# Row-number buffers for the gathers and scatters of the expert stage on the GPSIMD queue

A Trainium2 kernel in raw Bass, reviewed for correctness before it was run.

## The reference

~~~python
import numpy as np
import jax
import jax.numpy as jnp
def _softmax(x, axis=-1):
    return jax.nn.softmax(x, axis=axis)
def _gelu(x):
    return jax.nn.gelu(x, approximate=True)
def _silu(x):
    return jax.nn.silu(x)
def _sigmoid(x):
    return jax.nn.sigmoid(x)
def _layernorm(x, axis=-1, eps=1e-05):
    m = jnp.mean(x, axis=axis, keepdims=True)
    v = jnp.var(x, axis=axis, keepdims=True)
    return (x - m) / jnp.sqrt(v + eps)
def _scatter_add(tgt, idx, src, axis=0):
    return tgt.at[idx].add(src)
def _segment_sum(src, seg, n):
    return jax.ops.segment_sum(src, seg, n)
kernel_name = 'mk_gnn_ffn_d2_gnn_r16_1f936d'
def setup_inputs(seed: int=0):
    np.random.seed(seed)
    _w = jnp.asarray
    def _rec_inputs():
        import jax
        import jax.numpy as jnp
        _gk = jax.random.key(seed)
        x = -7.329e-05 + 0.9999 * jax.random.normal(jax.random.fold_in(_gk, 1), (625, 512), jnp.float32)
        src = jax.random.randint(jax.random.fold_in(_gk, 2), (20000,), 0, 625, jnp.int32)
        dst = jax.random.randint(jax.random.fold_in(_gk, 3), (20000,), 0, 625, jnp.int32)
        _o = jnp.argsort(dst, stable=True)
        src = src[_o]
        dst = dst[_o]
        return (x, src, dst)
    x, src, dst = _rec_inputs()
    def _L0_gnn_setup():
        import jax, jax.numpy as jnp
        import numpy as np
        N_NODES = 6250
        N_EDGES = 100000
        IN_CH = 512
        HID_CH = 128
        def _gcn_conv(x, edge_index, W_conv, b_conv):
            N = x.shape[0]
            loop = jnp.arange(N, dtype=edge_index.dtype)
            row = jnp.concatenate([edge_index[0], loop])
            col = jnp.concatenate([edge_index[1], loop])
            ones = jnp.ones(row.shape[0], dtype=x.dtype)
            deg = jax.ops.segment_sum(ones, col, num_segments=N)
            deg_inv_sqrt = jnp.where(deg > 0, jax.lax.rsqrt(deg), 0.0)
            norm = deg_inv_sqrt[row] * deg_inv_sqrt[col]
            h = x @ W_conv
            msg = h[row] * norm[:, None]
            out = jax.ops.segment_sum(msg, col, num_segments=N)
            return out + b_conv
        key = jax.random.key(seed)
        k1, k2, k3, k4, k5, k6 = jax.random.split(key, 6)
        x = jax.random.normal(k1, (N_NODES, IN_CH), dtype=jnp.float32)
        edge_index = jax.random.randint(k2, (2, N_EDGES), 0, N_NODES, dtype=jnp.int64)
        W_conv = jax.random.normal(k3, (IN_CH, HID_CH), dtype=jnp.float32) / np.sqrt(IN_CH)
        b_conv = jnp.zeros((HID_CH,), dtype=jnp.float32)
        W_lin = jax.random.normal(k4, (HID_CH, IN_CH), dtype=jnp.float32) / np.sqrt(HID_CH)
        b_lin = jnp.zeros((IN_CH,), dtype=jnp.float32)
        return {'x': x, 'edge_index': edge_index, 'W_conv': W_conv, 'b_conv': b_conv, 'W_lin': W_lin, 'b_lin': b_lin}
    _L0_gnn_all = _L0_gnn_setup()
    _L0_gnn_in = {k: v for k, v in _L0_gnn_all.items() if k in ('W_conv', 'b_conv', 'W_lin', 'b_lin')}
    del _L0_gnn_all
    def _L0_ffn_setup():
        import jax, jax.numpy as jnp
        import numpy as np
        MARK_AX, OP_ADD, OP_SUB = (0, 1, 2)
        ALU_LO, ALU_HI = (16, 32)
        AX_CARRY_LO, AX_CARRY_HI = (48, 64)
        OPCODE_BASE = 80
        OUTPUT_LO, OUTPUT_HI, CARRY = (128, 144, 160)
        NIB_A, NIB_B, OP_START = (0, 1, 10)
        RESULT, CARRY_OUT = (100, 101)
        GE_POS, GE_DIM = (8, 160)
        OPC_ADD, OPC_SUB = (25, 26)
        B, S, D = (8, 256, 512)
        def _decode_nibble(x, base):
            return jnp.argmax(x[..., base:base + 16] > 0.5, axis=-1).astype(x.dtype)
        def _pipeline(h, W, b):
            for i in range(3):
                h = jnp.einsum('bspd,od->bspo', h, W[i]) + b[i]
                if i < 2:
                    h = jax.nn.relu(h)
            return h
        key = jax.random.key(seed)
        kx, k1, k2, k3, k4 = jax.random.split(key, 5)
        x_bd = jax.random.uniform(kx, (B, S, D), dtype=jnp.float32)
        Wa = jax.random.normal(k1, (3, GE_DIM, GE_DIM), dtype=jnp.float32) * 0.05
        ba = jax.random.normal(k2, (3, GE_DIM), dtype=jnp.float32) * 0.05
        Ws = jax.random.normal(k3, (3, GE_DIM, GE_DIM), dtype=jnp.float32) * 0.05
        bs = jax.random.normal(k4, (3, GE_DIM), dtype=jnp.float32) * 0.05
        return {'x_bd': x_bd, 'Wa': Wa, 'ba': ba, 'Ws': Ws, 'bs': bs}
    _L0_ffn_all = _L0_ffn_setup()
    _L0_ffn_in = {k: v for k, v in _L0_ffn_all.items() if k in ('Wa', 'ba', 'Ws', 'bs')}
    del _L0_ffn_all
    def _L1_gnn_setup():
        import jax, jax.numpy as jnp
        import numpy as np
        N_NODES = 3125
        N_EDGES = 50000
        HIDDEN = 512
        LAYERS = 3
        key = jax.random.key(seed)
        k1, k2, k3 = jax.random.split(key, 3)
        x = jax.random.normal(k1, (N_NODES, HIDDEN), dtype=jnp.float32)
        edge_index = jax.random.randint(k2, (2, N_EDGES), 0, N_NODES, dtype=jnp.int64)
        W = jax.random.normal(k3, (LAYERS, HIDDEN, HIDDEN), dtype=jnp.float32) / np.float32(np.sqrt(HIDDEN))
        b = jnp.zeros((LAYERS, HIDDEN), dtype=jnp.float32)
        return {'x': x, 'edge_index': edge_index, 'W': W, 'b': b}
    _L1_gnn_all = _L1_gnn_setup()
    _L1_gnn_in = {k: v for k, v in _L1_gnn_all.items() if k in ('W', 'b')}
    del _L1_gnn_all
    def _L1_ffn_setup():
        import jax, jax.numpy as jnp
        import numpy as np
        DIM = 512
        DEPTH = 4
        E = 2 ** DEPTH
        HID = 4 * DIM
        B, S = (8, 256)
        def _fff_forward(x, Wr, br, W1, b1, W2, b2):
            Bb, Ss, D = x.shape
            E_ = W1.shape[0]
            depth = int(np.log2(E_))
            xf = x.reshape(-1, D)
            N = xf.shape[0]
            leaf = jnp.zeros((N,), jnp.int32)
            for d in range(depth):
                off = 2 ** d - 1
                cnt = 2 ** d
                logits = xf @ Wr[off:off + cnt].T + br[off:off + cnt]
                sel = jnp.take_along_axis(logits, leaf[:, None], axis=1)[:, 0]
                leaf = leaf * 2 + (sel > 0).astype(jnp.int32)
            onehot = jax.nn.one_hot(leaf, E_, dtype=xf.dtype)
            def body(acc, params):
                w1, bb1, w2, bb2, m = params
                h = jax.nn.gelu(xf @ w1 + bb1, approximate=False)
                y = h @ w2 + bb2
                return (acc + m[:, None] * y, None)
            out, _ = jax.lax.scan(body, jnp.zeros_like(xf), (W1, b1, W2, b2, onehot.T))
            return out.reshape(Bb, Ss, D)
        key = jax.random.key(seed)
        ks = jax.random.split(key, 7)
        sc_in = 1.0 / np.sqrt(DIM)
        sc_hid = 1.0 / np.sqrt(HID)
        return {'x': jax.random.normal(ks[0], (B, S, DIM), jnp.float32), 'Wr': jax.random.normal(ks[1], (E - 1, DIM), jnp.float32) * sc_in, 'br': jax.random.normal(ks[2], (E - 1,), jnp.float32) * 0.01, 'W1': jax.random.normal(ks[3], (E, DIM, HID), jnp.float32) * sc_in, 'b1': jax.random.normal(ks[4], (E, HID), jnp.float32) * 0.01, 'W2': jax.random.normal(ks[5], (E, HID, DIM), jnp.float32) * sc_hid, 'b2': jax.random.normal(ks[6], (E, DIM), jnp.float32) * 0.01}
    _L1_ffn_all = _L1_ffn_setup()
    _L1_ffn_in = {k: v for k, v in _L1_ffn_all.items() if k in ('Wr', 'br', 'W1', 'b1', 'W2', 'b2')}
    del _L1_ffn_all
    return {'x': x, 'src': src, 'dst': dst, 'L0_gnn_W_conv': _L0_gnn_in['W_conv'], 'L0_gnn_b_conv': _L0_gnn_in['b_conv'], 'L0_gnn_W_lin': _L0_gnn_in['W_lin'], 'L0_gnn_b_lin': _L0_gnn_in['b_lin'], 'L0_ffn_Wa': _L0_ffn_in['Wa'], 'L0_ffn_ba': _L0_ffn_in['ba'], 'L0_ffn_Ws': _L0_ffn_in['Ws'], 'L0_ffn_bs': _L0_ffn_in['bs'], 'L1_gnn_W': _L1_gnn_in['W'], 'L1_gnn_b': _L1_gnn_in['b'], 'L1_ffn_Wr': _L1_ffn_in['Wr'], 'L1_ffn_br': _L1_ffn_in['br'], 'L1_ffn_W1': _L1_ffn_in['W1'], 'L1_ffn_b1': _L1_ffn_in['b1'], 'L1_ffn_W2': _L1_ffn_in['W2'], 'L1_ffn_b2': _L1_ffn_in['b2']}
def reference(x, src, dst, L0_gnn_W_conv, L0_gnn_b_conv, L0_gnn_W_lin, L0_gnn_b_lin, L0_ffn_Wa, L0_ffn_ba, L0_ffn_Ws, L0_ffn_bs, L1_gnn_W, L1_gnn_b, L1_ffn_Wr, L1_ffn_br, L1_ffn_W1, L1_ffn_b1, L1_ffn_W2, L1_ffn_b2):
    import jax
    import jax.numpy as jnp
    def _L0_gnn_ref(x, edge_index, W_conv, b_conv, W_lin, b_lin):
        import jax, jax.numpy as jnp
        import numpy as np
        N_NODES = 6250
        N_EDGES = 100000
        IN_CH = 512
        HID_CH = 128
        def _gcn_conv(x, edge_index, W_conv, b_conv):
            N = x.shape[0]
            loop = jnp.arange(N, dtype=edge_index.dtype)
            row = jnp.concatenate([edge_index[0], loop])
            col = jnp.concatenate([edge_index[1], loop])
            ones = jnp.ones(row.shape[0], dtype=x.dtype)
            deg = jax.ops.segment_sum(ones, col, num_segments=N)
            deg_inv_sqrt = jnp.where(deg > 0, jax.lax.rsqrt(deg), 0.0)
            norm = deg_inv_sqrt[row] * deg_inv_sqrt[col]
            h = x @ W_conv
            msg = h[row] * norm[:, None]
            out = jax.ops.segment_sum(msg, col, num_segments=N)
            return out + b_conv
        h = _gcn_conv(x, edge_index, W_conv, b_conv)
        return h @ W_lin + b_lin
    def _L0_ffn_ref(x_bd, Wa, ba, Ws, bs):
        import jax, jax.numpy as jnp
        import numpy as np
        MARK_AX, OP_ADD, OP_SUB = (0, 1, 2)
        ALU_LO, ALU_HI = (16, 32)
        AX_CARRY_LO, AX_CARRY_HI = (48, 64)
        OPCODE_BASE = 80
        OUTPUT_LO, OUTPUT_HI, CARRY = (128, 144, 160)
        NIB_A, NIB_B, OP_START = (0, 1, 10)
        RESULT, CARRY_OUT = (100, 101)
        GE_POS, GE_DIM = (8, 160)
        OPC_ADD, OPC_SUB = (25, 26)
        B, S, D = (8, 256, 512)
        def _decode_nibble(x, base):
            return jnp.argmax(x[..., base:base + 16] > 0.5, axis=-1).astype(x.dtype)
        def _pipeline(h, W, b):
            for i in range(3):
                h = jnp.einsum('bspd,od->bspo', h, W[i]) + b[i]
                if i < 2:
                    h = jax.nn.relu(h)
            return h
        x = x_bd
        Bsz, seq, _ = x.shape
        x_ge = jnp.zeros((Bsz, seq, GE_POS, GE_DIM), dtype=x.dtype)
        x_ge = x_ge.at[..., 0, NIB_A].set(_decode_nibble(x, ALU_LO))
        x_ge = x_ge.at[..., 1, NIB_A].set(_decode_nibble(x, ALU_HI))
        x_ge = x_ge.at[..., 0, NIB_B].set(_decode_nibble(x, AX_CARRY_LO))
        x_ge = x_ge.at[..., 1, NIB_B].set(_decode_nibble(x, AX_CARRY_HI))
        x_ge = x_ge.at[..., :, OP_START + OPC_ADD].set(x[..., OPCODE_BASE + OPC_ADD][..., None])
        x_ge = x_ge.at[..., :, OP_START + OPC_SUB].set(x[..., OPCODE_BASE + OPC_SUB][..., None])
        mark = x[..., MARK_AX] > 0.5
        m_add = mark & (x[..., OP_ADD] > 0.5)
        m_sub = mark & ~(x[..., OP_ADD] > 0.5) & (x[..., OP_SUB] > 0.5)
        active = (m_add | m_sub).astype(x.dtype)
        y_add = _pipeline(x_ge, Wa, ba)
        y_sub = _pipeline(x_ge, Ws, bs)
        y = jnp.where(m_add[..., None, None], y_add, jnp.where(m_sub[..., None, None], y_sub, x_ge))
        res_lo = jnp.clip(jnp.round(y[..., 0, RESULT]), 0, 15).astype(jnp.int32)
        res_hi = jnp.clip(jnp.round(y[..., 1, RESULT]), 0, 15).astype(jnp.int32)
        oh_lo = jax.nn.one_hot(res_lo, 16, dtype=x.dtype) * active[..., None]
        oh_hi = jax.nn.one_hot(res_hi, 16, dtype=x.dtype) * active[..., None]
        carry = (jnp.round(y[..., 1, CARRY_OUT]) > 0.5).astype(x.dtype) * active
        out = x
        out = out.at[..., OUTPUT_LO:OUTPUT_LO + 16].add(2.0 * oh_lo)
        out = out.at[..., OUTPUT_HI:OUTPUT_HI + 16].add(2.0 * oh_hi)
        out = out.at[..., CARRY].add(carry)
        return out
    def _L1_gnn_ref(x, edge_index, W, b):
        import jax, jax.numpy as jnp
        import numpy as np
        N_NODES = 3125
        N_EDGES = 50000
        HIDDEN = 512
        LAYERS = 3
        n = x.shape[0]
        loops = jnp.arange(n, dtype=edge_index.dtype)
        src = jnp.concatenate([edge_index[0], loops])
        dst = jnp.concatenate([edge_index[1], loops])
        deg = jax.ops.segment_sum(jnp.ones_like(dst, dtype=x.dtype), dst, num_segments=n)
        dis = jax.lax.rsqrt(jnp.maximum(deg, 1.0))
        norm = (dis[src] * dis[dst])[:, None]
        for l in range(W.shape[0]):
            h = x @ W[l]
            msg = h[src] * norm
            agg = jax.ops.segment_sum(msg, dst, num_segments=n) + b[l]
            x = jax.nn.relu(agg)
        return x
    def _L1_ffn_ref(x, Wr, br, W1, b1, W2, b2):
        import jax, jax.numpy as jnp
        import numpy as np
        DIM = 512
        DEPTH = 4
        E = 2 ** DEPTH
        HID = 4 * DIM
        B, S = (8, 256)
        def _fff_forward(x, Wr, br, W1, b1, W2, b2):
            Bb, Ss, D = x.shape
            E_ = W1.shape[0]
            depth = int(np.log2(E_))
            xf = x.reshape(-1, D)
            N = xf.shape[0]
            leaf = jnp.zeros((N,), jnp.int32)
            for d in range(depth):
                off = 2 ** d - 1
                cnt = 2 ** d
                logits = xf @ Wr[off:off + cnt].T + br[off:off + cnt]
                sel = jnp.take_along_axis(logits, leaf[:, None], axis=1)[:, 0]
                leaf = leaf * 2 + (sel > 0).astype(jnp.int32)
            onehot = jax.nn.one_hot(leaf, E_, dtype=xf.dtype)
            def body(acc, params):
                w1, bb1, w2, bb2, m = params
                h = jax.nn.gelu(xf @ w1 + bb1, approximate=False)
                y = h @ w2 + bb2
                return (acc + m[:, None] * y, None)
            out, _ = jax.lax.scan(body, jnp.zeros_like(xf), (W1, b1, W2, b2, onehot.T))
            return out.reshape(Bb, Ss, D)
        return _fff_forward(x, Wr, br, W1, b1, W2, b2)
    edge_index = jnp.stack([src, dst])
    x = x + _L0_gnn_ref(_layernorm(x, axis=-1), edge_index, L0_gnn_W_conv, L0_gnn_b_conv, L0_gnn_W_lin, L0_gnn_b_lin)
    x = x + _L0_ffn_ref(_layernorm(x, axis=-1)[None], L0_ffn_Wa, L0_ffn_ba, L0_ffn_Ws, L0_ffn_bs)[0]
    x = x + _L1_gnn_ref(_layernorm(x, axis=-1), edge_index, L1_gnn_W, L1_gnn_b)
    x = x + _L1_ffn_ref(_layernorm(x, axis=-1)[None], L1_ffn_Wr, L1_ffn_br, L1_ffn_W1, L1_ffn_b1, L1_ffn_W2, L1_ffn_b2)[0]
    return x
_drawn_inputs = setup_inputs
def setup_inputs(seed=0):
    import zlib
    import numpy as np
    out = dict(_drawn_inputs(seed))
    spreads = {'L0_gnn_b_conv': (0.0, 0.1), 'L0_gnn_b_lin': (0.0, 0.1), 'L1_gnn_b': (0.0, 0.1)}
    factors = {'L1_ffn_b1': 8.0, 'L1_ffn_b2': 8.0}
    for name, (base, spread) in spreads.items():
        noise = np.random.default_rng([zlib.crc32(name.encode()), seed]).standard_normal(out[name].shape)
        drawn = base * np.exp(spread * noise) if base else spread * noise
        out[name] = jnp.asarray(drawn.astype(out[name].dtype))
    for name, factor in factors.items():
        out[name] = (out[name] * factor).astype(out[name].dtype)
    return out
~~~

## The kernel before

This version failed with a data race:

~~~text
RaceCondition: Single-core race (core 0)
WRITE(C) without proper synchronization with prior op READ(C) that updates tile_out_stored0 to 128, but this WRITE only waited on tile_out_stored0 >= 112.
Prior Instruction I-512 :  PL DMACopy out=[dt.float32@out_0_set:[[256, 1250], [1, 256]]] in=[dt.float32@XT_set+1024:[[2504, 128], [1, 256]], dt.int32@C_set+921:[[3130, 128], [1, 1]], R[Pool_val_1249_510]] queue=qPoolDynamic mode=Copy oob_is_err=False cce_op=AluOpType.add single_packet=False ant_dge_precooked=False  update:S[tile_out_stored0]+=16
Current Instruction I-526 :  PL TensorCopy out=[dt.int32@C_set+921:[[3130, 128], [1, 1]]] in=[dt.int32@C_set:R[Pool_tmp_531][[3130, 128], [1, 1]]]  update:S[row_numbers_picked]++1
~~~

Parts that the change does not touch are left out, as marked.

~~~python
from contextlib import ExitStack
import numpy as np
import concourse.bass as bass
from concourse import mybir
F32 = mybir.dt.float32
BF16 = mybir.dt.bfloat16
F16 = mybir.dt.float16
I32 = mybir.dt.int32
U32 = mybir.dt.uint32
ALU = mybir.AluOpType
ACT = mybir.ActivationFunctionType
AX = mybir.AxisListType
N_NODES, DIM, N_EDGES = 625, 512, 20000
NCH = 5
NC = N_NODES // NCH
KD = DIM // 128
HALF = (N_NODES + 1) // 2
NPAD = 2 * HALF
HALVES = ((0, HALF), (HALF, N_NODES))
EPS = 1e-5
RING = 4
GROUP = RING * NC
EG = N_EDGES // GROUP
LAST = NC + 2
SW = NPAD + 2
DW = NC + 1
ACT_D = 2
GE = 160
GM, GT = 128, GE - 128
CASES = 4
NT = CASES + 1
NF = 5
RESULT = 100
NE, HID = 16, 2048
MH = HID // 128
SA, SB_ = 64, 32
ROWS = SA + SB_
FIXED = 2
MORE = (N_NODES - 1) // SA
MAX_PAIRS = NE // 2 + -(-MORE // 2)
TAB = 2 * MAX_PAIRS
ROUND = 12582912.0
EMPTY = 8192.0
def build(nc, x, src, dst, Wconv, bconv, Wlin, blin, Wa, ba, Ws, bs, Wg, bg, Wr, br, W1, b1, W2, b2, out):
    ctx = ExitStack()
    with ctx:
        ctx.enter_context(nc.allow_non_contiguous_dma(reason="small bias columns"))
        def sb(name, shape, dt=F32):
            return ctx.enter_context(nc.sbuf_tensor(name, shape, dt))
        def sem(name):
            return ctx.enter_context(nc.semaphore(name))
        w1_sb = [sb(f"w1_{b}", [128, KD, HID]) for b in range(2)]
        w2_sb = [sb(f"w2_{b}", [128, MH, DIM]) for b in range(2)]
        xs = sb("xs", [128, NCH, DIM])
        xn = sb("xn", [128, NCH, DIM])
        XT = sb("XT", [128, 4 * NPAD])
        H = sb("H", [128, NCH * DIM])
        FB = sb("FB", [128, 4 * NPAD])
        C = sb("C", [128, NCH, NPAD])
        G = sb("G", [128, KD * DIM])
        ident = sb("ident", [128, 128])
        ones = sb("ones", [128, 16])
        ones16 = sb("ones16", [128, 128], BF16)
        tri16 = sb("tri16", [128, 128], BF16)
        iota_i = XT[:, 1792:1792 + NPAD].bitcast(I32)
        rev_i = H[:, 1512:1512 + NCH * 64].bitcast(I32)
        part_i = H[:, 1840:1841].bitcast(I32)
        iota = sb("iota", [128, NPAD], F16)
        rev = sb("rev", [128, NCH, 64], F16)
        stats = sb("stats", [128, NCH, 6])
        mv = sb("mv", [128, NCH, 2])
        rstd = sb("rstd", [128, NCH])
        bconv_c = sb("bconv_c", [128, 1])
        bg_c = sb("bg_c", [128, 2, KD])
        bf_c = sb("bf_c", [128, NT])
        b3_c = sb("b3_c", [2 * CASES, 1])
        br_b = sb("br_b", [128, 15])
        wr_T = sb("wr_T", [128, KD, 32])
        dis_c = sb("dis_c", [128, NCH])
        w3_T = sb("w3_T", [128, NT, 2 * CASES])
        feat = sb("feat", [128, NCH, NF, 2])
        small = sb("small", [128, 760])
        ranges = sb("ranges", [1, 3, NCH], I32)
        npairs_t = sb("npairs_t", [1, 1], I32)
        home = small[:, 728:744]
        thr = small[:, 640:656]
        tab = small[0:1, 684:684 + TAB + 2].bitcast(I32)
        offs = small[:, 518:518 + (TAB + 2) * NCH].rearrange("p (t c) -> p t c", c=NCH)
        P = ctx.enter_context(nc.psum_tensor("P", [128, 8, 512], F32))
        x_dram = nc.dram_tensor("normed_rows", [N_NODES, DIM], F32, kind="Internal").ap()
        sqd = H[:, 1512:1512 + ACT_D * DW // 2].bitcast(BF16).rearrange("p (r n) -> p r n", r=ACT_D)
        S = H[:, 0:RING * SW // 2].bitcast(BF16).rearrange("p (r n) -> p r n", r=RING)
        D = H[:, RING * SW // 2:RING * (SW + DW) // 2].bitcast(BF16).rearrange("p (r n) -> p r n", r=RING)
        assert RING * (SW + DW) // 2 <= 1512
        loops = G[:, 0:NCH * NC].bitcast(BF16)
        ident16 = loops[0:NC, GROUP:GROUP + NC]
        wconv = H[:, 1880:1880 + DIM].rearrange("p (k n) -> p k n", k=KD)
        h0 = FB[:, 1764:1764 + NCH * 128].rearrange("p (c n) -> p c n", c=NCH)
        ei = FB[0:EG, 0:2 * GROUP].bitcast(I32).rearrange("p (s e) -> p s e", s=2)
        er = FB[0:EG, 2 * GROUP:4 * GROUP].rearrange("p (s e) -> p s e", s=2)
        ew = 2 * EG - 1
        ef = small[:, 0:2 * RING * ew].rearrange("p (s j g) -> p s j g", s=2, j=RING)
        blin_b = H[:, 640:640 + DIM]
        ct = [FB[0:NC, b * NPAD:b * NPAD + N_NODES] for b in range(2)]
        XTn = XT[:, :].rearrange("p (k n) -> p k n", k=KD)
        Hn = H[:, :].rearrange("p (c n) -> p c n", c=NCH)
        Gw = G[:, :].rearrange("p (k n) -> p k n", k=KD)
        wlin = XT[:, 0:DIM]
        wnat = XT[:, 640:640 + 5 * 128].rearrange("p (b n) -> p b n", b=5)
        wmid = sb("wmid", [128, 5, 128])
        win = G[:, 1024:1024 + 4 * GE].rearrange("p (c o) -> p c o", c=CASES)
        win_tail = G[:, 1024 + CASES * GE:1024 + CASES * (GE + GT)].rearrange("p (c o) -> p c o", c=CASES)
        fT = G[:, 0:N_NODES]
        y3T = H[0:2 * CASES, 2 * N_NODES:3 * N_NODES]
        agg0 = H[:, 0:N_NODES]
        def ffn_features(layer, t):
            if t < CASES:
                return (FB if layer else XT)[:, t * N_NODES:(t + 1) * N_NODES]
            return H[:, layer * N_NODES:(layer + 1) * N_NODES]
        def ffn_group(g):
            layer, h, t = g // (2 * NT), g // NT % 2, g % NT
            return (layer, t) + HALVES[h]
        bg2_b = FB[:, 0:DIM]
        fold = FB[:, DIM:DIM + 16]
        lgT = FB[:, 640:640 + N_NODES]
        wr_nat = XT[0:15, 1280:1280 + DIM]
        h_sb = H[:, 0:3 * DIM].rearrange("p (t n) -> p t n", t=3)
        xT = [H[:, 1536 + b * KD * SA:1536 + (b + 1) * KD * SA].rearrange("p (k s) -> p k s", k=KD) for b in range(2)]
        xTB = H[:, 2048:2048 + KD * SB_].rearrange("p (k s) -> p k s", k=KD)
        hT = FB[:, 0:MH * SA].rearrange("p (m s) -> p m s", m=MH)
        hTB = FB[:, MH * SA:MH * ROWS].rearrange("p (m s) -> p m s", m=MH)
        y_sb = [XT[:, 1024 + b * 256:1280 + b * 256] for b in range(2)]
        y_sbB = XT[:, 384:512]
        sel = XT[:, 1792:1792 + NCH * SA].rearrange("p (c s) -> p c s", c=NCH)
        x_row = XT[:, 0:256]
        x_rowB = XT[:, 256:384]
        in_tile = C[:, :, :].rearrange("p c n -> p (c n)")[:, 0:(TAB + 2) * NCH].rearrange("p (t c) -> p t c", c=NCH)
        tok_tile = C[:, :, :].rearrange("p c n -> p (c n)")[:, 160:160 + (TAB + 2) * NCH].rearrange("p (t c) -> p t c", c=NCH)
        slots = C[:, :, :].rearrange("p c n -> p (c n)")[:, 320:320 + NCH * SA].rearrange("p (c s) -> p c s", c=NCH)
        slotsB = C[:, :, :].rearrange("p c n -> p (c n)")[:, 640:640 + NCH * SB_].rearrange("p (c s) -> p c s", c=NCH)
        rows_f = C[:, :, :].rearrange("p c n -> p (c n)")[:, 800:800 + 2 * (TAB + 2)].rearrange("p (a t) -> p a t", a=2)
        rows_i = C[:, :, :].rearrange("p c n -> p (c n)")[:, 860:860 + 2 * (TAB + 2)].bitcast(I32).rearrange("p (a t) -> p a t", a=2)
        row_in, row_out = (C[:, :, :].rearrange("p c n -> p (c n)")[:, 920 + i:921 + i].bitcast(I32) for i in range(2))
        row_inB, row_outB = (C[:, :, :].rearrange("p c n -> p (c n)")[:, 922 + i:923 + i].bitcast(I32) for i in range(2))
        spos = C[:, :, :].rearrange("p c n -> p (c n)")[:, 930:930 + NCH]
        b1_nat = G[0:4 * NE, 0:DIM]
        b1T = G[:, 512:512 + NE * (MH + 1)].rearrange("p (e m) -> p e m", e=NE)
        b1T_flat = G[:, 512:512 + NE * (MH + 1)]
        bT = [G[:, 800 + b * (MH + 1):800 + (b + 1) * (MH + 1)] for b in range(2)]
        b2_rows = G[:, 1024:1024 + DIM]
        part, half_of, quarter_of, part_t = (small[:, 756 + i:757 + i] for i in range(4))
        token = small[:, 721:721 + NCH]
        def sv(at, *dims):
            n = int(np.prod(dims))
            v = small[:, at:at + n]
            names = " ".join(f"d{i}" for i in range(len(dims)))
            if len(dims) > 1:
                v = v.rearrange(f"p ({names}) -> p {names}", **{f"d{i}": d for i, d in enumerate(dims)})
            return v
        leaf = sv(150, NCH, NE)
        keys = sv(716, NCH)
        oh16 = small[:, 230:230 + NCH * NE // 2].bitcast(BF16).rearrange("p (c e) -> p c e", e=NE)
        s_edges, s_x, s_wconv, s_blin, s_cols = (sem(n) for n in ("edges_in", "x_in", "wconv_in", "blin_in", "cols_in"))
        s_wlin, s_ffnw, s_win, s_gw, s_bg2 = (sem(n) for n in ("wlin_in", "ffnw_in", "win_in", "gnnw_in", "bg2_in"))
        s_w1 = [sem(f"w1_in{b}") for b in range(2)]
        s_w2 = [[sem(f"w2_in{b}_{q}") for q in range(4)] for b in range(2)]
        s_iota, s_ident, s_rev, s_ones, s_loops, s_winz = (sem(n) for n in
            ("iota_ready", "ident_ready", "rev_ready", "ones_ready", "loops_ready", "win_cleared"))
        s_pool = sem("pool_chain")
        s_wz = sem("ffn_weights_cleared")
        s_dve = sem("dve_chain")
        s_var, s_std, s_ln = sem("var_ready"), sem("std_ready"), sem("layernorm_ready")
        s_tp, s_tpc = sem("transposed"), sem("transposed_copied")
        s_h0, s_h0c = sem("h0_ready"), sem("h0_copied")
        s_onehot, s_used = sem("onehot_ready"), sem("onehot_used")
        s_er, s_mm, s_ecol, s_mmrow, s_range = (sem(n) for n in ("edge_floats", "group_min_max", "edge_columns", "min_max_rows", "ranges_ready"))
        s_near, s_dhot, s_go = sem("square_distances"), sem("target_onehot_ready"), sem("group_start")
        s_blk, s_h0s = sem("block_counted"), sem("h0_scaled")
        s_sq, s_disc, s_ct, s_turned, s_A = (sem(n) for n in
            ("sqrt_degree_ready", "inverse_ready", "block_scaled", "block_turned", "adjacency_ready"))
        s_agg0, s_agg0c, s_lin, s_x1 = sem("agg0_ready"), sem("agg0_copied"), sem("lin_ready"), sem("x1_ready")
        s_feat, s_fT, s_fTc, s_wmid, s_wmidc = (sem(n) for n in ("feat_ready", "featT", "featT_copied", "wmid_T", "wmid_copied"))
        s_fm, s_fd, s_fa, s_y3 = sem("ffn_mm"), sem("ffn_dve_copied"), sem("ffn_act_copied"), sem("ffn_out_ready")
        s_fTz = sem("inputs_cleared")
        s_sel = sem("tile0_selector_ready")
        s_y3c, s_wint = sem("ffn_out_copied"), sem("win_tail_copied")
        s_xsum = sem("x1_plus_norm")
        s_gh, s_ghc, s_ga, s_gac, s_x3 = (sem(n) for n in ("gnn_h", "gnn_h_copied", "gnn_agg", "gnn_agg_copied", "x3_ready"))
        s_lg, s_oh, s_rank, s_table = (sem(n) for n in ("logits", "onehot16", "ranks", "table_ready"))
        s_wrz, s_fold, s_lgT, s_lgc = (sem(n) for n in ("router_cleared", "fold_ready", "logits_by_feature", "logits_copied"))
        s_b2, s_b1, s_b1T, s_b1Tc = (sem(n) for n in
            ("b2_in", "b1_in", "b1_transposed", "b1_copied"))
        s_b2z, s_xst, s_ost, s_slots, s_rows, s_idx = (sem(n) for n in
            ("b2_cleared", "normed_stored", "x3_stored", "slots_ready", "slot_rows", "row_numbers"))
        s_xr, s_xrB, s_rowB = sem("tile_rows_in"), sem("more_rows_in"), sem("more_cleared")
        s_yst, s_ystB = [sem(f"tile_out_stored{b}") for b in range(2)], sem("more_out_stored")
        s_ycpB, s_rin, s_held, s_yfree = sem("more_out_copied"), sem("row_numbers_picked"), sem("gpsimd_held"), sem("tile_out_free")
        s_xrow, s_xrowc = sem("tile0_rows"), sem("tile0_rows_copied")
        s_xT, s_xTc = sem("tile_transposed"), sem("tile_copied")
        s_h, s_hc, s_hT, s_gelu, s_l2 = (sem(n) for n in ("hidden_bank", "hidden_copied", "hidden_transposed", "gelu_done", "expert_out"))
        s_bTc, s_ycp, s_w1u = sem("tile_bias_copied"), sem("y_copied"), sem("w1_rows_used")
        s_xTB, s_xTBc, s_hB, s_hBc, s_hTB, s_geluB, s_l2B = (sem(n) for n in ("more_transposed",
            "more_copied", "more_hidden", "more_hidden_copied", "more_hidden_transposed", "more_gelu", "more_out"))
        block = ctx.enter_context(nc.Block())
        ALL_CHUNKS = ((0, NCH),)
        LAST_CHUNKS = ((0, 3), (3, 4), (4, 5))
        def rows16(n):
            return ((0, n // 16 * 16), (n // 16 * 16, n))
        n_ffnw = [0]
        @block.sync
        def _(sp):
            for i, e in enumerate((src, dst)):
                sp.dma_start(ei[:, i, :], e.rearrange("(g e) -> g e", e=GROUP)).then_inc(s_edges, 16)
            xv = x.rearrange("(c p) d -> p c d", p=NC)
            for a, b in rows16(NC):
                sp.dma_start(xs[a:b, :, :], xv[a:b]).then_inc(s_x, 16)
            sp.dma_start(wconv, Wconv.rearrange("(k p) n -> p k n", p=128)).then_inc(s_wconv, 16)
            sp.wait_ge(s_wz, 1)
            sp.dma_start(bconv_c[:, :], bconv.rearrange("(p a) -> p a", a=1)).then_inc(s_cols, 16)
            for l in range(2):
                sp.dma_start(bg_c[:, l, :], bg[l, :].rearrange("(k p) -> p k", p=128)).then_inc(s_cols, 16)
            sp.dma_start(br_b[0:NC, :], br.rearrange("(a n) -> a n", a=1).to_broadcast([NC, 15])).then_inc(s_cols, 16)
            for q, (w, b) in enumerate(((Wa, ba), (Ws, bs))):
                loads = [(wnat[:, q, :], w[1, 0:GM, 0:GM]),
                         (wnat[:, 2, 2 * q * GT:2 * (q + 1) * GT].rearrange("p (s n) -> p s n", s=2),
                          w[1, 0:GM, GM:GE].unsqueeze(1).to_broadcast([GM, 2, GT])),
                         (b3_c[4 * q:4 * q + 2, :], b[2, RESULT:RESULT + 2].rearrange("(p a) -> p a", a=1)),
                         (b3_c[4 * q + 2:4 * q + 4, :], b[2, RESULT:RESULT + 2].rearrange("(p a) -> p a", a=1))]
                for c in (2 * q, 2 * q + 1):
                    tail = slice(c * GT, (c + 1) * GT)
                    loads += [(wnat[tail, 3, :], w[1, GM:GE, 0:GM]),
                              (wnat[tail, 4, tail], w[1, GM:GE, GM:GE]),
                              (bf_c[:, c:c + 1], b[1, 0:GM].rearrange("(p a) -> p a", a=1)),
                              (bf_c[tail, CASES:NT], b[1, GM:GE].rearrange("(p a) -> p a", a=1)),
                              (w3_T[:, c, 2 * c:2 * c + 2], w[2, RESULT:RESULT + 2, 0:GM].rearrange("r p -> p r")),
                              (w3_T[tail, CASES, 2 * c:2 * c + 2], w[2, RESULT:RESULT + 2, GM:GE].rearrange("r p -> p r"))]
                for to, what in loads:
                    sp.dma_start(to, what).then_inc(s_ffnw, 16)
                    n_ffnw[0] += 16
            sp.dma_start(wr_nat, Wr).then_inc(s_ffnw, 16)
            n_ffnw[0] += 16
            sp.wait_ge(s_winz, 1)
            for q, (w, b) in enumerate(((Wa, ba), (Ws, bs))):
                for s in range(2):
                    for f0, i0 in ((0, 0), (2, 35)):
                        for f in range(2):
                            r = 2 * (f0 + f) + s
                            sp.dma_start(win[r:r + 1, 2 * q + s, :], w[0, :, i0 + f:i0 + f + 1].rearrange("o a -> a o")).then_inc(s_win, 16)
                    sp.dma_start(win[8 + s:9 + s, 2 * q + s, :], b[0:1, :]).then_inc(s_win, 16)
            for b in range(2):
                for k in range(KD):
                    sp.dma_start(w1_sb[b][:, k, :], W1[b, k * 128:(k + 1) * 128, :]).then_inc(s_w1[b], 16)
                for q in range(4):
                    sp.dma_start(w2_sb[b][:, 4 * q:4 * q + 4, :],
                                 W2[b, q * DIM:(q + 1) * DIM, :].rearrange("(p m) n -> p m n", p=128)).then_inc(s_w2[b][q], 16)
            sp.wait_ge(s_blk, NCH)
            sp.dma_start(blin_b[0:NC, :], blin.rearrange("(a n) -> a n", a=1).to_broadcast([NC, DIM])).then_inc(s_blin, 16)
            sp.wait_ge(s_h0, 2)
            sp.dma_start(wlin, Wlin).then_inc(s_wlin, 16)
            sp.wait_ge(s_y3, 3)
            for l in range(3):
                if l:
                    sp.wait_ge(s_gh, NCH * l)
                sp.dma_start(Gw, Wg[l].rearrange("(k p) n -> p k n", p=128)).then_inc(s_gw, 16)
                if l == 0:
                    sp.dma_start(bg2_b[0:NC, :], bg[2:3, :].to_broadcast([NC, DIM])).then_inc(s_bg2, 16)
            sp.wait_ge(s_gh, NCH * 3)
            sp.dma_start(b1_nat, b1.rearrange("e (q n) -> (e q) n", q=4)).then_inc(s_b1, 16)
            sp.wait_ge(s_b2z, 1)
            sp.dma_start(b2_rows[0:NE, :], b2).then_inc(s_b2, 16)
            for c in range(NCH):
                sp.wait_ge(s_x3, c + 1)
                for a, b in rows16(NC):
                    sp.dma_start(out[c * NC + a:c * NC + b, :], xs[a:b, c, :]).then_inc(s_ost, 16)
                sp.wait_ge(s_ln, 3 * NCH + c + 1)
                for a, b in rows16(NC):
                    sp.dma_start(x_dram[c * NC + a:c * NC + b, :], xn[a:b, c, :]).then_inc(s_xst, 16)
            sp.wait_ge(s_table, 1)
            last = sp.value_load(npairs_t[0:1, 0:1], min_val=NE // 2 - 1, max_val=MAX_PAIRS - 1)
            with sp.Fori(0, last) as p:
                for b in range(2):
                    done = 2 * p + b + 1
                    e = sp.value_load(tab[0:1, bass.ds(done + 1, 1)], min_val=0, max_val=NE - 1)
                    for k in range(KD):
                        if k < KD - 1:
                            sp.wait_ge(s_w1u, (done - 1) * (KD - 1) + k + 1)
                        else:
                            sp.wait_ge(s_h, done * 2)
                        sp.dma_start(w1_sb[b][:, k, :], W1[bass.ds(e, 1), k * 128:(k + 1) * 128, :].rearrange("a p n -> (a p) n")).then_inc(s_w1[b], 16)
                    for q in range(4):
                        sp.wait_ge(s_l2, 4 * (done - 1) + q + 1)
                        sp.dma_start(w2_sb[b][:, 4 * q:4 * q + 4, :],
                                     W2[bass.ds(e, 1), q * DIM:(q + 1) * DIM, :].rearrange("a (p m) n -> p (a m) n", p=128)).then_inc(s_w2[b][q], 16)
        @block.gpsimd
        def _(pool):
            n = [0]
            def link(ins):
                n[0] += 1
                ins.then_inc(s_pool, 1)
                pool.wait_ge(s_pool, n[0])
            nc.gpsimd.iota(iota_i[:, :], pattern=[[1, NPAD]], base=0, channel_multiplier=0).then_inc(s_iota, 1)
            nc.gpsimd.iota(part_i, pattern=[[0, 1]], base=0, channel_multiplier=1)
            nc.gpsimd.iota(rev_i, pattern=[[0, NCH * 4], [-1, 16]], base=16, channel_multiplier=0).then_inc(s_rev, 1)
            nc.gpsimd.memset(wnat[:, 4, :], 0.0)
            nc.gpsimd.memset(w3_T[:, :, :], 0.0).then_inc(s_wz, 1)
            nc.gpsimd.memset(wr_T[:, :, :], 0.0).then_inc(s_wrz, 1)
            link(nc.gpsimd.memset(ident[:, :], 0.0))
            nc.gpsimd.affine_select(out=ident[:, :], in_=ident[:, :], compare_op=ALU.not_equal, fill=1.0, base=0,
                                    pattern=[[-1, 128]], channel_multiplier=1).then_inc(s_ident, 1)
            nc.gpsimd.memset(ones[:, :], 1.0).then_inc(s_ones, 1)
            link(nc.gpsimd.memset(ones16[:, :], 1.0))
            nc.gpsimd.affine_select(out=tri16[:, :], in_=ones16[:, :], compare_op=ALU.is_gt, fill=0.0, base=0,
                                    pattern=[[1, 128]], channel_multiplier=-1).then_inc(s_ones, 1)
            nc.gpsimd.memset(S[:, :, NPAD:SW], 1.0).then_inc(s_ones, 1)
            link(nc.gpsimd.memset(loops[:, :], 0.0))
            nc.gpsimd.affine_select(out=ident16, in_=ident16, compare_op=ALU.not_equal, fill=1.0, base=0,
                                    pattern=[[-1, NC]], channel_multiplier=1).then_inc(s_loops, 1)
            nc.gpsimd.memset(G[:, 1024:1024 + 4 * GE], 0.0).then_inc(s_winz, 1)
            pool.wait_ge(s_blk, NCH)
            nc.gpsimd.memset(fT, 0.0).then_inc(s_fTz, 1)
            pool.wait_ge(s_fTc, 1)
            nc.gpsimd.tensor_tensor(xs[0:NC, :, :], xs[0:NC, :, :], xn[0:NC, :, :], ALU.add).then_inc(s_xsum, 1)
            pool.wait_ge(s_gh, NCH * 3)
            nc.gpsimd.memset(b2_rows, 0.0).then_inc(s_b2z, 1)
            pool.sem_inc(s_yfree, 2)
            pool.wait_ge(s_xst, 16 * 2 * NCH)
            pool.wait_ge(s_table, 1)
            last = pool.value_load(npairs_t[0:1, 0:1], min_val=NE // 2 - 1, max_val=MAX_PAIRS - 1)
            pool.wait_ge(s_idx, 2)
            def hold(sem, value):
                pool.wait_ge(sem, value)
                pool.sem_inc(s_held, 1)
            def pick(to, which, i, count):
                nc.gpsimd.tensor_copy(to, rows_i[:, which, bass.ds(i, 1)]).then_inc(s_rin, 1)
                hold(s_rin, count)
            def gather(i, count):
                pick(row_in, 0, i, count)
                nc.gpsimd.indirect_dma_start(out=x_row, out_offset=None, in_=x_dram.rearrange("t (g n) -> (t g) n", g=2),
                                             in_offset=bass.IndirectOffsetOnAxis(ap=row_in, axis=0),
                                             bounds_check=2 * N_NODES - 1, oob_is_err=False).then_inc(s_xr, 16)
            def scatter(i, b, count):
                pick(row_out, 0, i, count)
                nc.gpsimd.indirect_dma_start(out=out.rearrange("t (g n) -> (t g) n", g=2),
                                             out_offset=bass.IndirectOffsetOnAxis(ap=row_out, axis=0), in_=y_sb[b], in_offset=None,
                                             bounds_check=2 * N_NODES - 1, oob_is_err=False, compute_op=ALU.add).then_inc(s_yst[b], 16)
            pool.wait_ge(s_xT, 1)
            gather(1, 1)
            pick(row_inB, 1, 2 * last, 2)
            pool.wait_ge(s_rowB, 1)
            nc.gpsimd.indirect_dma_start(out=x_rowB, out_offset=None, in_=x_dram.rearrange("t (g n) -> (t g) n", g=4),
                                         in_offset=bass.IndirectOffsetOnAxis(ap=row_inB, axis=0),
                                         bounds_check=4 * N_NODES - 1, oob_is_err=False).then_inc(s_xrB, 16)
            pool.wait_ge(s_ost, 16 * 2 * NCH)
            with pool.Fori(0, last) as p:
                for b in range(2):
                    i = 2 * p + b
                    hold(s_xT, i + 2)
                    gather(i + 2, 2 * i + 3)
                    hold(s_ycp, i + 2)
                    scatter(i, b, 2 * i + 4)
                    hold(s_yst[b], 16 * p + 16)
                    pool.sem_inc(s_yfree, 1)
            hold(s_ycp, 2 * last + 2)
            scatter(2 * last, 0, 4 * last + 3)
            pick(row_outB, 1, 2 * last, 4 * last + 4)
            pool.wait_ge(s_ycpB, 1)
            nc.gpsimd.indirect_dma_start(out=out.rearrange("t (g n) -> (t g) n", g=4),
                                         out_offset=bass.IndirectOffsetOnAxis(ap=row_outB, axis=0), in_=y_sbB, in_offset=None,
                                         bounds_check=4 * N_NODES - 1, oob_is_err=False, compute_op=ALU.add).then_inc(s_ystB, 16)
            hold(s_ycp, 2 * last + 3)
            scatter(2 * last + 1, 1, 4 * last + 5)
            for b in range(2):
                hold(s_yst[b], 16 * last + 32)
            pool.wait_ge(s_ystB, 16)
        @block.scalar
        def _(act):
            batch_no = [0]
            def sqrt_var(batches=ALL_CHUNKS):
                for first, end in batches:
                    batch_no[0] += 1
                    act.wait_ge(s_var, batch_no[0])
                    nc.scalar.activation(rstd[0:NC, first:end], rstd[0:NC, first:end], ACT.Sqrt).then_inc(s_std, 1)
            tp_no = [0]
            def copy_chunk(c, bank):
                tp_no[0] += 1
                act.wait_ge(s_tp, tp_no[0])
                nc.scalar.activation(XTn[:, :, c * NC:(c + 1) * NC], P[:, bank, 0:KD * NC].rearrange("p (k n) -> p k n", k=KD),
                                     ACT.Copy).then_inc(s_tpc, 1)
            def copy_transposed(bank=0):
                for c in range(NCH):
                    copy_chunk(c, bank + c)
            act.wait_ge(s_ones, 3)
            nc.scalar.activation(rstd[0:1, 0:1], ones[0:1, 0:1], ACT.Sqrt)
            act.wait_ge(s_range, 1)
            def target_onehots(t):
                lo_g = act.value_load(ranges[0:1, 0, t:t + 1], min_val=0, max_val=EG - 1)
                length = act.value_load(ranges[0:1, 1, t:t + 1], min_val=1, max_val=EG)
                base = act.value_load(ranges[0:1, 2, t:t + 1], min_val=0, max_val=NCH * EG)
                even = t * NC - t % 2
                with act.Fori(0, length) as u:
                    act.wait_ge(s_dhot, (base + u) * ACT_D + ACT_D)
                    act.sem_inc(s_go, 1)
                    for j in range(ACT_D):
                        near = nc.scalar.activation(sqd[0:NC, j, :], iota[0:NC, even:even + DW], ACT.Square,
                                                    bias=ef[0:NC, 1, j, bass.ds(lo_g + u, 1)], scale=-1.0)
                    near.then_inc(s_near, 1)
                    act.wait_ge(s_near, base + u + 1)
                    for j in range(ACT_D):
                        act.wait_ge(s_used, (base + u) * RING + j + 1)
                        nc.scalar.activation(D[0:NC, j, :], sqd[0:NC, j, :], ACT.Relu, bias=ones[0:NC, 0:1], scale=-1.0).then_inc(s_dhot, 1)
            target_onehots(0)
            sqrt_var()
            def into_c(t):
                b0, cols = 2 * (t % 3), slice(t * NC, (t + 1) * NC)
                act.wait_ge(s_turned, t + 1)
                nc.scalar.activation(C[0:NC, 0:4, cols], P[0:NC, b0, 0:4 * NC].rearrange("p (m n) -> p m n", m=4), ACT.Copy)
                nc.scalar.activation(C[0:NC, 4, cols], P[0:NC, b0 + 1, 0:NC], ACT.Copy).then_inc(s_A, 1)
            for t in range(NCH):
                if t < NCH - 1:
                    target_onehots(t + 1)
                    if t > 0:
                        into_c(t - 1)
                b0 = 2 * (t % 3)
                act.wait_ge(s_blk, t + 1)
                nc.scalar.activation(dis_c[0:NC, t:t + 1], P[0:NC, b0 + 1, LAST - 1:LAST], ACT.Sqrt, bias=ones[0:NC, 0:1]).then_inc(s_sq, 1)
                if t == 0:
                    act.wait_ge(s_wmid, 1)
                    nc.scalar.activation(wmid[:, 0:4, :], P[:, 6, :].rearrange("p (b n) -> p b n", b=4), ACT.Copy).then_inc(s_wmidc, 1)
                    nc.scalar.activation(wmid[:, 4, :], P[:, 7, 128:256], ACT.Copy).then_inc(s_wmidc, 1)
                    act.wait_ge(s_wrz, 1)
                    nc.scalar.activation(wr_T[:, :, 0:15], P[:, 7, 0:KD * 15].rearrange("p (k o) -> p k o", k=KD), ACT.Copy).then_inc(s_wmidc, 1)
                else:
                    copy_chunk(t - 1, 6)
                act.wait_ge(s_disc, t + 1)
                if t >= 2:
                    act.wait_ge(s_turned, t - 1)
                nc.scalar.activation(ct[t % 2][:, 0:GROUP], P[0:NC, b0, 0:GROUP], ACT.Copy, scale=dis_c[0:NC, t:t + 1])
                nc.scalar.activation(ct[t % 2][:, GROUP:N_NODES], P[0:NC, b0 + 1, 0:NC], ACT.Copy, scale=dis_c[0:NC, t:t + 1]).then_inc(s_ct, 1)
            into_c(3)
            copy_chunk(4, 6)
            act.wait_ge(s_h0, 1)
            nc.scalar.activation(h0[0:NC, 0:4, :], P[0:NC, 7, :].rearrange("p (c n) -> p c n", c=4), ACT.Copy).then_inc(s_h0c, 1)
            act.wait_ge(s_h0, 2)
            nc.scalar.activation(h0[0:NC, 4, :], P[0:NC, 4, 0:128], ACT.Copy).then_inc(s_h0c, 1)
            act.wait_ge(s_cols, 16 * 4)
            for i, (a, b) in enumerate(HALVES):
                act.wait_ge(s_agg0, i + 1)
                nc.scalar.activation(agg0[:, a:b], P[:, 2 + i, 0:b - a], ACT.Identity, bias=bconv_c[:, 0:1]).then_inc(s_agg0c, 1)
            sqrt_var()
            act.wait_ge(s_ffnw, n_ffnw[0])
            for g in range(1, 4 * NT, 2):
                layer, t, a, b = ffn_group(g)
                act.wait_ge(s_fm, g + 1)
                nc.scalar.activation(ffn_features(layer, t)[:, a:b], P[:, g % 8, 0:b - a], ACT.Relu,
                                     bias=(bf_c[:, t:t + 1] if layer else 0.0)).then_inc(s_fa, 1)
            act.wait_ge(s_y3, 2)
            nc.scalar.activation(y3T[:, HALF:N_NODES], P[0:2 * CASES, 5, 0:N_NODES - HALF], ACT.Identity, bias=b3_c[:, 0:1]).then_inc(s_y3c, 1)
            sqrt_var()
            copy_transposed()
            for l in range(2):
                for g in range(2 * KD):
                    m, (a, b) = g // 2, HALVES[g % 2]
                    act.wait_ge(s_ga, l * (2 * KD) + g + 1)
                    nc.scalar.activation(XTn[:, m, a:b], P[:, (5 + g) % 8, 0:b - a], ACT.Relu,
# ... lines 465 to 476 left out
            def tile_out(p, b, end=False):
# ... lines 478 to 495 left out
                act.wait_ge(s_l2, 4 * i + 4)
                nc.scalar.activation(y_sb[b], P[:, 7, 0:256], ACT.Copy).then_inc(s_ycp, 1)
                if more:
                    act.wait_ge(s_l2B, 1)
# ... lines 500 to 824 left out
        def _(dve):
# ... lines 826 to 871 left out
            def onehots(t):
# ... lines 873 to 876 left out
                with dve.Fori(0, length) as u:
                    for j in range(RING):
                        dve.wait_ge(s_used, (base + u) * RING + j + 1)
                        hot = ts(S[0:NC, j, 0:NPAD], iota[0:NC, :], ef[0:NC, 0, j, bass.ds(lo_g + u, 1)], None, ALU.is_equal)
                        if j >= ACT_D:
                            hot = ts(D[0:NC, j, :], iota[0:NC, even:even + DW], ef[0:NC, 1, j, bass.ds(lo_g + u, 1)], None, ALU.is_equal)
                        hot.then_inc(s_onehot, 1)
            def invert(t):
# ... lines 885 to 1101 left out
            def tile_copies(p, b, end=False):
                i = 2 * p + b
                e = dve.value_load(tab[0:1, bass.ds(i, 1)], min_val=0, max_val=NE - 1)
                for t in range(2):
                    dve.wait_ge(s_h, 2 * i + t + 1)
                    nc.vector.tensor_copy(h_sb[:, t, :].rearrange("p (r n) -> p r n", r=4), P[:, t, :].rearrange("p (n r) -> p r n", r=4)).then_inc(s_hc, 1)
                    if t == 0:
                        nc.vector.tensor_copy(bT[b], b1T_flat[:, bass.ds(e * (MH + 1), MH + 1)]).then_inc(s_bTc, 1)
                if end and b == 0:
                    dve.wait_ge(s_hB, 1)
# ... lines 1112 to 1121 left out
_INS = ["x", "src", "dst", "L0_gnn_W_conv", "L0_gnn_b_conv", "L0_gnn_W_lin", "L0_gnn_b_lin", "L0_ffn_Wa", "L0_ffn_ba",
        "L0_ffn_Ws", "L0_ffn_bs", "L1_gnn_W", "L1_gnn_b", "L1_ffn_Wr", "L1_ffn_br", "L1_ffn_W1", "L1_ffn_b1",
        "L1_ffn_W2", "L1_ffn_b2"]
def kernel(**inputs):
# ... lines 1126 to 1131 left out
    for name in _INS:
        a = _np.ascontiguousarray(inputs[name])
        arrays[f"in_{name}"] = a
        args.append(nc.dram_tensor(f"in_{name}", a.shape, _mybir.dt.from_np(a.dtype), kind="ExternalInput").ap())
    args.append(nc.dram_tensor("out_0", (N_NODES, DIM), _mybir.dt.float32, kind="ExternalOutput").ap())
# ... lines 1137 to 1140 left out
~~~

## The change

The expert stage adds each tile's output rows to `out` with an indirect accumulate DMA whose row numbers are first copied into a one-column buffer. The change gives each output parity its own column, `row_out[0]` and `row_out[1]`. The row numbers of the last odd tile can then be written while the DMA of the last even tile may still be reading its own. The five one-column buffers are laid out afresh at columns 920 to 924 of `C`.

~~~diff
--- before.py
+++ after.py
@@ -139,10 +139,9 @@
         slots = C[:, :, :].rearrange("p c n -> p (c n)")[:, 320:320 + NCH * SA].rearrange("p (c s) -> p c s", c=NCH)
         slotsB = C[:, :, :].rearrange("p c n -> p (c n)")[:, 640:640 + NCH * SB_].rearrange("p (c s) -> p c s", c=NCH)
         rows_f = C[:, :, :].rearrange("p c n -> p (c n)")[:, 800:800 + 2 * (TAB + 2)].rearrange("p (a t) -> p a t", a=2)
         rows_i = C[:, :, :].rearrange("p c n -> p (c n)")[:, 860:860 + 2 * (TAB + 2)].bitcast(I32).rearrange("p (a t) -> p a t", a=2)
-        row_in, row_out = (C[:, :, :].rearrange("p c n -> p (c n)")[:, 920 + i:921 + i].bitcast(I32) for i in range(2))
-        row_inB, row_outB = (C[:, :, :].rearrange("p c n -> p (c n)")[:, 922 + i:923 + i].bitcast(I32) for i in range(2))
+        row_in, row_inB, row_outB, *row_out = (C[:, :, :].rearrange("p c n -> p (c n)")[:, 920 + i:921 + i].bitcast(I32) for i in range(5))
         spos = C[:, :, :].rearrange("p c n -> p (c n)")[:, 930:930 + NCH]
         b1_nat = G[0:4 * NE, 0:DIM]
         b1T = G[:, 512:512 + NE * (MH + 1)].rearrange("p (e m) -> p e m", e=NE)
         b1T_flat = G[:, 512:512 + NE * (MH + 1)]
@@ -338,11 +337,11 @@
                 nc.gpsimd.indirect_dma_start(out=x_row, out_offset=None, in_=x_dram.rearrange("t (g n) -> (t g) n", g=2),
                                              in_offset=bass.IndirectOffsetOnAxis(ap=row_in, axis=0),
                                              bounds_check=2 * N_NODES - 1, oob_is_err=False).then_inc(s_xr, 16)
             def scatter(i, b, count):
-                pick(row_out, 0, i, count)
+                pick(row_out[b], 0, i, count)
                 nc.gpsimd.indirect_dma_start(out=out.rearrange("t (g n) -> (t g) n", g=2),
-                                             out_offset=bass.IndirectOffsetOnAxis(ap=row_out, axis=0), in_=y_sb[b], in_offset=None,
+                                             out_offset=bass.IndirectOffsetOnAxis(ap=row_out[b], axis=0), in_=y_sb[b], in_offset=None,
                                              bounds_check=2 * N_NODES - 1, oob_is_err=False, compute_op=ALU.add).then_inc(s_yst[b], 16)
             pool.wait_ge(s_xT, 1)
             gather(1, 1)
             pick(row_inB, 1, 2 * last, 2)
~~~

## The check

The check is the build for the chip, then a run in the instruction-level simulator with its race detector on. The run must end, and the outputs must be finite and agree with the reference within bounds. The ways it can end:

A. it passes
B. a data race: two accesses to the same memory (SBUF, PSUM or DRAM) that nothing orders, a PSUM bank conflict among them
C. a semaphore race: a wait that different increments can meet, or an increment or clear that is not ordered with a wait and can change what the wait sees
D. deadlock or hang: instructions wait on each other for ever, whether the build finds the cycle, the simulator stops, or the run times out
E. NaN or inf turns up in an output or on the way
F. wrong values: finite, but they differ from the reference by more than the check allows
G. a read of memory that was never written or still holds another tile's data, or an access out of bounds
H. the build refuses the kernel: no space, an operand or instruction that the hardware rules do not allow, or a check of the builder such as low-precision accumulation
I. the chip stops the program with an error

## The review, before the run

**The reported race.** The last wait on `tile_out_stored0` inside the loop is `hold(s_yst[b], 16 * p + 16)` at `p = last - 1`, which is `16*last`. The report says 112, so `last = 7`, the lower bound `NE // 2 - 1`. The prior DMA is therefore `scatter(2 * last, 0, ...)` after the loop. The write is the `pick` of `scatter(2 * last + 1, 1, ...)`, which shared column 921 with it. With `row_out[b]` these are columns 923 and 924, so this pair no longer conflicts.

**Reuse of each `row_out[b]`.** Inside the loop every scatter is followed by its own full wait, so the next `pick` of the same parity is ordered. The `pick` of tile 14 follows `s_yst[0] >= 112`. The `pick` of tile 15 follows `s_yst[1] >= 112`. Safe.

**Layout.** `TAB = 26`, so `rows_f` covers columns 800–855 and `rows_i` covers 860–915. The new columns are 920–924 and `spos` starts at 930. No visible view overlaps. The starred unpacking takes five views: three names and a list of two. Each `pick` writes all 128 partitions before the DMA reads them.

**`row_in`, `row_inB`, `row_outB`.** `row_in` is rewritten only after `hold(s_xT, i + 2)`, which follows the transpose of the earlier gathered rows. The other two are written once each.

**`s_rin` counts.** Two picks precede the loop. Each trip `i` waits for `2i+3` and `2i+4`, so the loop ends at `4*last+2`. The tail waits for `4*last+3`, `+4` and `+5`. Exact.

**`s_ycp`.** Scatter `i` waits for `i+2`, one more than the tile count, so an extra increment must exist in the omitted code. The earlier run reached the `pick` behind `hold(s_ycp, 2 * last + 3)`, so that wait can be met.

**`s_yfree`.** It starts at 2 and gains one per completed in-loop scatter, reaching `2*last+2`. That matches two buffers and `2*last+2` tiles.

**Overlapping accumulates into `out`.** The quarter-row scatter is issued without a wait for tile 14's scatter. The earlier run issued it before the reported instruction and did not flag it. Tile 15's scatter is the same kind of access on the same queue. Some risk remains.

**Final waits: least trust.** The block ends with

`for b in range(2): hold(s_yst[b], 16 * last + 32)`

The GPSIMD block is shown whole, and `s_yst[b]` is raised there only by `scatter`, by 16 per DMA. `Fori(0, last)` runs `p = 0 .. last-1`, because the tail handles tiles `2*last` and `2*last+1`. Each parity thus gets `last` scatters in the loop and one in the tail, for a total of `16*(last+1) = 16*last + 16`. At `last = 7` that is 128, while the wait asks for 144.

The omitted code could raise `s_yst` by a starting 16, as some other semaphores here appear to be raised. The tool message closes that: the tail scatter on parity 0 "updates tile_out_stored0 to 128", which is exactly eight DMAs from zero.

The alternative is an in-loop race at `p = 6` with a starting 16. That would break the same rule at `p = 0`, with 32 against 16. The loop's own `16 * p + 16` is also exact only when counting from zero.

The old version stopped at the race before reaching this line. With the race removed, GPSIMD reaches `hold(s_yst[0], 144)` and nothing further increments that semaphore.

**Numerics.** The change moves only index columns and alters no value, so nothing new arises there.

Chances: A 6%, B 6%, C 2%, D 82%, E 0.5%, F 2%, G 0.5%, H 1%, I 0%.

Forecast: D

## The result

The version deadlocked.

~~~text
DeadlockException: Deadlock detected!
simulate(): machine quiescent with 5 timeline(s) still parked — deadlock:
  core 0 I-3676: parked on SemWait { wait: SyncWait { sync_type: semaphore, id: 97, ant_name: Some("barrier_Pool_Activation_PE_DVE_SP_release"), wait_mode: sem_ge_imm, wait_value: Some(1), wait_reg: None }, receive_overhead_ns: 4 }
  core 0 I-3678: parked on SemWait { wait: SyncWait { sync_type: semaphore, id: 97, ant_name: Some("barrier_Pool_Activation_PE_DVE_SP_release"), wait_mode: sem_ge_imm, wait_value: Some(1), wait_reg: None }, receive_overhead_ns: 12 }
  core 0 I-3680: parked on SemWait { wait: SyncWait { sync_type: semaphore, id: 97, ant_name: Some("barrier_Pool_Activation_PE_DVE_SP_release"), wait_mode: sem_ge_imm, wait_value: Some(1), wait_reg: None }, receive_overhead_ns: 11 }
  core 0 I-3682: parked on SemWait { wait: SyncWait { sync_type: semaphore, id: 97, ant_name: Some("barrier_Pool_Activation_PE_DVE_SP_release"), wait_mode: sem_ge_imm, wait_value: Some(1), wait_reg: None }, receive_overhead_ns: 0 }
  core 0 I-545: parked on SemWait { wait: SyncWait { sync_type: semaphore, id: 197, ant_name: Some("tile_out_stored0"), wait_mode: sem_ge_reg, wait_value: None, wait_reg: Some("Pool_tmp_542") }, receive_overhead_ns: 8 }
  The program has branches, so an instruction said to be still to come may never run.
  Core 0: PL is stuck at I-545 (EventSemaphore, just after kernel.py:342): tile_out_stored0 (Sem197) is 128 and must be >= 144. Everything found on this core that adds to it has run; PL I-512 (DMACopy, kernel.py:342) is the last in program order.
  Core 0: ACT is stuck at I-3676 (EventSemaphore, just after kernel.py:496): barrier_Pool_Activation_PE_DVE_SP_release (Sem97) is 0 and must be >= 1. PL I-3685 (EventSemaphore) would add 4, but comes 5 instructions after I-545, where PL is stuck.
  Core 0: DVE is stuck at I-3680 (EventSemaphore, just after kernel.py:1106): barrier_Pool_Activation_PE_DVE_SP_release (Sem97) is 0 and must be >= 1. PL I-3685 (EventSemaphore) would add 4, but comes 5 instructions after I-545, where PL is stuck.
  Core 0: SP is stuck at I-3682 (EventSemaphore): barrier_Pool_Activation_PE_DVE_SP_release (Sem97) is 0 and must be >= 1. PL I-3685 (EventSemaphore) would add 4, but comes 5 instructions after I-545, where PL is stuck.
  Core 0: PE is stuck at I-3678 (EventSemaphore, just after kernel.py:790): barrier_Pool_Activation_PE_DVE_SP_release (Sem97) is 0 and must be >= 1. PL I-3685 (EventSemaphore) would add 4, but comes 5 instructions after I-545, where PL is stuck.
~~~

## The repair

A later version passed the same check. Against the failing version:

~~~diff
--- before.py
+++ after.py
@@ -363,19 +363,19 @@
             scatter(2 * last, 0, 4 * last + 3)
             pick(row_outB, 1, 2 * last, 4 * last + 4)
             pool.wait_ge(s_ycpB, 1)
             nc.gpsimd.indirect_dma_start(out=out.rearrange("t (g n) -> (t g) n", g=4),
                                          out_offset=bass.IndirectOffsetOnAxis(ap=row_outB, axis=0), in_=y_sbB, in_offset=None,
                                          bounds_check=4 * N_NODES - 1, oob_is_err=False, compute_op=ALU.add).then_inc(s_ystB, 16)
             hold(s_ycp, 2 * last + 3)
             scatter(2 * last + 1, 1, 4 * last + 5)
             for b in range(2):
-                hold(s_yst[b], 16 * last + 32)
+                hold(s_yst[b], 16 * last + 16)
             pool.wait_ge(s_ystB, 16)
         @block.scalar
         def _(act):
             batch_no = [0]
             def sqrt_var(batches=ALL_CHUNKS):
                 for first, end in batches:
                     batch_no[0] += 1
                     act.wait_ge(s_var, batch_no[0])
                     nc.scalar.activation(rstd[0:NC, first:end], rstd[0:NC, first:end], ACT.Sqrt).then_inc(s_std, 1)
~~~

## Why

**The fault.** The GPSIMD block ends with a wait for more than the kernel ever adds:

`for b in range(2):` / `hold(s_yst[b], 16 * last + 32)`

Only `scatter` raises `s_yst[b]` on the GPSIMD queue, by 16 per DMA. In `with pool.Fori(0, last) as p:` each parity gets one scatter per trip, so `last` scatters. The tail adds one more per parity: `scatter(2 * last, 0, ...)` and `scatter(2 * last + 1, 1, ...)`. The total is `16 * last + 16`. The wait asks for one DMA more than that, whatever `last` is.

**The numbers in the message.** The tool reports that `tile_out_stored0` is 128 and must be >= 144. From `16 * last + 32 = 144`, `last` is 7. Seven scatters in the loop and one in the tail give 8 × 16 = 128, the value found. The same figure shows that `Fori(0, last)` makes `last` trips: one trip more would have reached 144.

**Who waits for whom.** In program order the DMACopy I-512 is the last instruction that adds to `tile_out_stored0`. It is the tail scatter of parity 0, which the earlier race report also names as bringing the semaphore to 128. The wait I-545 comes after it on the same queue. The tool adds that everything found on the core that adds to this semaphore has run. GPSIMD therefore waits for an increment that does not exist; no other engine holds it up.

The other four engines are secondary. ACT, PE, DVE and SP are parked on the closing barrier, which PL I-3685 would release, and that instruction lies 5 instructions after I-545.

**Where it came from.** The change did not introduce the line. The earlier version has the same wait and stopped at the race before reaching it. The race was on the shared `row_out`: the `pick` of tile `2 * last + 1` rewrote the column while the DMA of tile `2 * last` could still read it. Giving each parity its own column removed that conflict and let the run reach the wait.

**The repair.** The single changed line is `hold(s_yst[b], 16 * last + 16)`. It cures the fault. The new count equals the total that each parity receives, so the wait still holds GPSIMD until the last scatter of that parity has landed in full. Each scatter inside the loop is followed by its own full wait, so at the end only one DMA per parity is outstanding and the count cannot be filled by a later one. The repaired version passed. The `row_out[b]` split stays as it was and has nothing to do with the hang. Correcting the wait alone, without the split, would leave the race in place (not run).

**Not settled.** The wait for `b = 1` was never reached. The arithmetic gives the same shortfall of 16 there (not run). Only `last = 7` appears in the runs.

## On a chip

The chip would hang as well (not run): by the code shown and the tool's message, nothing ever raises the semaphore above 128, so GPSIMD can never pass the wait for 144. The Trainium skill's "Debugging Trainium Hangs" lists an unsatisfiable semaphore wait among the causes of a hang, which ends in a timed-out execute.

## The review in hindsight

The review was right in both letter and line. The deciding step was to count each parity's increments over the loop and the tail and set the sum against the last wait: "a total of `16*(last+1) = 16*last + 16`. At `last = 7` that is 128, while the wait asks for 144." The run printed exactly those two numbers.

It also closed one escape that the omitted code left open, a starting increment of 16; a later increment from omitted code was excluded by the run's message. It read "updates tile_out_stored0 to 128" in the old race report as eight DMAs from zero, and it checked that a starting 16 would already break the same rule at the first trip.

It further saw that the old version had stopped before this wait. That explains why a line outside the diff could decide the result. The 6% kept for a race, for which the review named the overlapping accumulates into `out`, was not borne out: the repaired version passes with those scatters unchanged.

## What to carry to other kernels

When a fix removes the first failure, check the code after that point as if it were new, since the earlier run may not have executed it. For a wait that drains a semaphore at the end of a block, add up the increments of the loop and of the tail and compare the exact total with the wait. A race report such as this one prints the value to which a known instruction brings the semaphore, and that value can help settle the starting count and the trip count.
